# A change to a kernel

A Trainium2 kernel in raw Bass. Each change is traced through the code before it is run; then its result is given, and at the end why.

## The inputs

From the reference program:

~~~python
kernel_name = 'mk_adaln_d1_jaxref_r8_40161d'
_drawn_inputs = setup_inputs
def setup_inputs(seed: int=0):
    np.random.seed(seed)
    _w = jnp.asarray
    def _L0_attn_setup():
        import jax, jax.numpy as jnp
        import numpy as np
        B, L, E, H = (4, 128, 128, 16)
        D = E // H
        SPARSITY = 0.4
        NEG_INF = jnp.float32(-1e+30)
        key = jax.random.key(seed)
        ks = jax.random.split(key, 8)
        s = 0.02
        return {'hidden_states': jax.random.normal(ks[0], (B, L, E), jnp.float32), 'qkv_w': jax.random.normal(ks[1], (3 * E, E), jnp.float32) * s, 'qkv_b': jax.random.normal(ks[2], (3 * E,), jnp.float32) * s, 'r_w1': jax.random.normal(ks[3], (E // 4, E), jnp.float32) * s, 'r_b1': jax.random.normal(ks[4], (E // 4,), jnp.float32) * s, 'r_w2': jax.random.normal(ks[5], (H, E // 4), jnp.float32) * s, 'r_b2': jax.random.normal(ks[6], (H,), jnp.float32) * s}
    _L0_attn_in = _L0_attn_setup()
    def _L0_ffn_setup():
        import jax, jax.numpy as jnp
        import numpy as np
        B, T, D, E = (4, 128, 128, 8)
        HD = 4 * D
        key = jax.random.key(seed)
        k1, k2, k3, k4 = jax.random.split(key, 4)
        std = 0.5 * D ** (-0.5)
        bound = 3.0 ** 0.5 * std
        x = jax.random.normal(k1, (B, T, D), dtype=jnp.float32)
        router_w = jax.random.normal(k2, (E, D), dtype=jnp.float32) * 0.02
        expert_fc = jax.random.uniform(k3, (E, D, HD), dtype=jnp.float32, minval=-bound, maxval=bound)
        expert_proj = jax.random.normal(k4, (E, D, HD), dtype=jnp.float32) * 0.02
        return {'x': x, 'router_w': router_w, 'expert_fc': expert_fc, 'expert_proj': expert_proj}
    _L0_ffn_in = _L0_ffn_setup()
    _L0_c = _w((lambda *s: np.random.randn(*s).astype(np.float32) * 0.05)(1, 128))
    _L0_wmod = _w((lambda *s: np.random.randn(*s).astype(np.float32) * 0.05)(128, 6 * 128) * 128 ** (-0.5))
    _d = {'L0_attn_hidden_states': _L0_attn_in['hidden_states'], 'L0_attn_qkv_w': _L0_attn_in['qkv_w'], 'L0_attn_qkv_b': _L0_attn_in['qkv_b'], 'L0_attn_r_w1': _L0_attn_in['r_w1'], 'L0_attn_r_b1': _L0_attn_in['r_b1'], 'L0_attn_r_w2': _L0_attn_in['r_w2'], 'L0_attn_r_b2': _L0_attn_in['r_b2'], 'L0_ffn_router_w': _L0_ffn_in['router_w'], 'L0_ffn_expert_fc': _L0_ffn_in['expert_fc'], 'L0_ffn_expert_proj': _L0_ffn_in['expert_proj'], 'L0_c': _L0_c, 'L0_wmod': _L0_wmod}
    _x0 = _d['L0_attn_hidden_states']
    _d['L0_attn_hidden_states'] = jax.random.normal(jax.random.fold_in(jax.random.key(seed), 1), (1, 2048, 128), dtype=_x0.dtype)
    del _x0
    return _d
def setup_inputs(seed=0):
    import zlib
    import numpy as np
    out = dict(_drawn_inputs(seed))
    spreads = {}
    factors = {'L0_attn_qkv_w': 8.0,
     'L0_attn_qkv_b': 8.0,
     'L0_attn_r_w1': 8.0,
     'L0_attn_r_b1': 8.0,
     'L0_attn_r_w2': 8.0}
    for name, (base, spread) in spreads.items():
        noise = np.random.default_rng([zlib.crc32(name.encode()), seed]).standard_normal(out[name].shape)
        drawn = base * np.exp(spread * noise) if base else spread * noise
        out[name] = jnp.asarray(drawn.astype(out[name].dtype))
    for name, factor in factors.items():
        out[name] = (out[name] * factor).astype(out[name].dtype)
    return out
~~~

## The kernel

This version passes the check below. Parts that the changes do not touch are left out, as marked.

~~~python
import itertools
from contextlib import ExitStack
import concourse.bass as bass
from concourse import mybir
P = 128
F32 = mybir.dt.float32
BF16 = mybir.dt.bfloat16
FP16 = mybir.dt.float16
I32 = mybir.dt.int32
U32 = mybir.dt.uint32
ALU = mybir.AluOpType
ACT = mybir.ActivationFunctionType
AX = mybir.AxisListType
L = 2048
E = 128
H = 16
D = E // H
KEEP = int(L * 0.4)
NT = L // P
NP = H // 2
# ... lines 21 to 24 left out
BLOCKS = 7
STEPS = 13
# ... lines 27 to 29 left out
PARTS = 3
KROWS = 6 * D
SROWS = KROWS + PARTS
KTCOLS = 7 * P
ROWS = 32
GROUPS = P // ROWS
CODES = GROUPS * BLOCKS
NQ = 4
CHUNK = L // NQ
NCH = NP * NQ
UPC = 16
LEAD = 28
KSTEPS = 7
# ... lines 43 to 48 stand in the diff
    return 2 * s if s < SHARED else 12 if s == SHARED else 2 * (s - SHARED - 1) + 1
def unit_order():
# ... lines 51 to 56 left out
ORDER = unit_order()
NU = len(ORDER)
LAST = [max(u for u in range(NU) if ORDER[u][0] == n) for n in range(NCH)]
def ring_table():
    ring = [("unit", u) for u in range(LEAD)]
    for n in range(NCH):
        for j in range(UPC):
            if j == TURN_AFTER and n % NQ == 1 and n // NQ + 1 < NP:
                ring.append(("turn", n // NQ + 1))
            if LEAD + UPC * n + j < NU:
                ring.append(("unit", LEAD + UPC * n + j))
    return ring
RING_USE = ring_table()
RING_AT = {use: pos for pos, use in enumerate(RING_USE)}
NE = 8
HD = 4 * E
SLOT_TILES = NT + NE - 1
FETCH = 8
NOBODY = float(1 << 20)
ROUNDS = 11
CHUNKS = 8
CT = L // CHUNKS
def constants():
    import numpy as np
    p = np.arange(P)
    cols = {}
    cols["ident"] = np.eye(P)
    cols["same_head"] = (p[:, None] % H == p[None, :] % H)
# ... lines 85 to 94 left out
    add = np.zeros((P, NP, STEPS))
    for i in range(NP):
        add[:, i, :6] = 2 * i
        add[:, i, 7:] = 2 * i + 1
        add[:, i, 6] = np.where(p < REM, 2 * i, np.where(p >= GAP, 2 * i + 1, 1 << 20))
    cols["row_add"] = add.reshape(P, -1)
    cols["shift"] = (np.where(p % H % 2 == 0, 0, GAP) - 1.0 - NOT_KEPT)[:, None]
    holds = ((p < REM) | (p >= GAP))
# ... lines 103 to 108 stand in the diff
    cols["slot_tile"] = np.broadcast_to(np.repeat(np.arange(SLOT_TILES), NE), (P, SLOT_TILES * NE))
    st = np.zeros((ROUNDS + 1, 4))
    for r in range(ROUNDS):
        st[r] = np.arange(4) * (2.0 ** -4) * 4.0 ** -r
    cols["steps"] = np.broadcast_to(st.reshape(1, -1), (P, 4 * (ROUNDS + 1)))
    at, n = {}, 0
    for k, v in cols.items():
# ... lines 116 to 119 left out
def build(nc, x, w_q, w_kv, b_q, b_kv, w_r1, b_r1, w_r2, b_r2, c_col, wmod, w_route, w_fc, w_proj, const, out):
# ... lines 121 to 125 left out
    with ExitStack() as ctx:
        def sb(name, shape, dt=F32):
            return ctx.enter_context(nc.sbuf_tensor(name, shape, dt))
        def ps(name, shape, dt=F32):
            return ctx.enter_context(nc.psum_tensor(name, shape, dt))
        def sem(name):
            return ctx.enter_context(nc.semaphore(name))
        X = sb("X", [P, NT, E])
# ... lines 134 to 148 left out
        ones = sb("ones", [P, P])
# ... lines 150 to 188 left out
        G = sb("G", [P, 2, STEPS, 2 * D])
# ... lines 190 to 192 left out
        VS = sb("VS", [P, 2, STEPS, 32])
        KT = sb("KT", [P, 2, KTCOLS], BF16)
        QS = sb("QS", [P, 2, L], BF16)
# ... lines 196 to 200 left out
        MT = sb("MT", [2 * PARTS * 4, 2, P], BF16)
        PR = sb("PR", [P, KSTEPS, 1024])
        flat = PR[:, :, :].rearrange("p k c -> p (k c)")
        work = flat.rearrange("p (n c) -> p n c", c=CT)
        count_scratch = work[:, 0:3, :]
# ... lines 206 to 211 stand in the diff
        gate = sb("gate", [P, 2, E])
        gsign = sb("gsign", [P, 2, E])
# ... lines 214 to 216 left out
        WROUTE = sb("WROUTE", [P, NE])
        lowerb = sb("lowerb", [P, P], BF16)
# ... lines 219 to 234 stand in the diff
        number16 = sb("number16", [P, NT], FP16)
        in_tile = sb("in_tile", [P, 2, NT, SLOT_TILES], FP16)
        empty = sb("empty", [P, SLOT_TILES])
        owner = sb("owner", [P, SLOT_TILES], I32)
        TE = sb("TE", [P, SLOT_TILES, NE])
# ... lines 240 to 252 left out
        ST = ps("ST", [P, 2, 1024])
        SC = ps("SC", [P, RING, 512])
        OP = ps("OP", [P, 512])
        MP, MI = SC[:, 1, :], SC[:, 2, :]
        def bank(pos):
            return SC[:, pos % RING, :]
        def bank16(pos):
            return SC[:, pos % RING, :].bitcast(BF16)
# ... lines 261 to 267 stand in the diff
            return ST[0:2 * PARTS * 4, (KSTEPS * (n - 1) + 3) % 2, 512:576].bitcast(BF16)
# ... lines 269 to 275 stand in the diff
        ident, same_head, before = cc("ident"), cc("same_head"), cc("before")
        token, row_add, steps = cc("token"), cc("row_add"), cc("steps")
# ... lines 278 to 287 left out
        mt_ready = sem("mt_ready")
        mrow = sem("mrow")
# ... lines 290 to 299 left out
        v_ready = sem("v_ready")
        o_norm = sem("o_norm")
        gathered = sem("gathered")
        k_step = sem("k_step")
        ktr_done = sem("ktr_done")
        prep_ready = sem("prep_ready")
        pv_done = sem("pv_done")
        v_step = sem("v_step")
        rec_ready = sem("rec_ready")
        prepared0 = sem("prepared0")
        gate_ready = sem("gate_ready")
        gated = sem("gated")
# ... lines 312 to 314 left out
        lanes_ready = sem("lanes_ready")
# ... lines 316 to 337 left out
        code_copied = sem("code_copied")
        ktr_odd = sem("ktr_odd")
# ... lines 340 to 345 stand in the diff
        exp_done = sem("exp_done")
        xt2_done = sem("xt2_done")
# ... lines 348 to 378 left out
        tail_step = sem("tail_step")
        xn2_ready = sem("xn2_ready")
        route_done = sem("route_done")
        oh_ready = sem("oh_ready")
# ... lines 383 to 389 left out
        block = ctx.enter_context(nc.Block())
# ... lines 391 to 394 left out
        def _(sp):
            for g in range(4):
                sp.dma_start(X[:, 4 * g:4 * g + 4, :], x_t[:, 4 * g:4 * g + 4, :]).then_inc(x_in[g], 16)
# ... lines 398 to 409 left out
            sp.wait_ge(qparts_out, 16 * PARTS)
            sp.wait_ge(qs_zero, 2)
            def load_q(i):
                for e in range(2):
                    src = q_parts_dram[2 * i + e:2 * i + e + 1, :, :, :].rearrange("h a d l -> (h a d) l")
                    for row, k in ((0, 3), (3, 2), (5, 1)):
                        sp.dma_start(QS[64 * e + D * row:64 * e + D * (row + k), i % 2, :],
                                     src[0:D * k, :]).then_inc([qs_even, qs_odd][i % 2], 16)
# ... lines 418 to 424 stand in the diff
            load_q(0)
            load_q(1)
# ... lines 427 to 431 left out
            for n in range(NCH):
                if n % NQ == 0 and 1 <= n // NQ < NP - 1:
                    sp.wait_ge(st_filled, KSTEPS * n)
# ... lines 435 to 443 left out
            sp.wait_ge(added, 16 * SLOT_TILES)
        @block.gpsimd
        def _(pool):
# ... lines 447 to 449 left out
            nc.gpsimd.memset(VS[:, :, :, :], 0.0).then_inc(pool_step, 1)
            nc.gpsimd.memset(RS[:, :, :], 0.0).then_inc(pool_step, 1)
            nc.gpsimd.memset(G[:, :, :, :], 0.0).then_inc(pool_step, 1)
# ... lines 453 to 484 left out
            def gathers(i, tiles=range(STEPS), fetched=gathered):
                pool.wait_ge(idx_ready, i + 1)
                if i >= 2:
                    pool.wait_ge(v_ready, i)
                    pool.wait_ge(o_norm, 2 * (i - 2))
                for s in tiles:
                    if i >= 2:
                        pool.wait_ge(exp_done, KSTEPS * GATHER_FROM[i] + 2 * s + 1)
                    pool.indirect_dma_start(
                        G[:, i % 2, slot_of(s), :], None, kv_dram,
                        bass.IndirectOffsetOnAxis(ap=idx[:, i, s:s + 1].bitcast(U32), axis=0),
                        bounds_check=L * H - 1, oob_is_err=False).then_inc(fetched, 16)
            def prep(i):
                b = i % 2
                pool.wait_ge(gathered, 16 * (STEPS * i))
                steps_done = 7 * (i - 1)
                k = G[:, b, :, 0:D]
                def rep(ap, n):
                    return ap.rearrange("p s (a d) -> p s a d", a=1).to_broadcast([P, STEPS, n, D])
                def stack(c, n):
                    return KS[:, b, :, D * c:D * (c + n)].rearrange("p s (a d) -> p s a d", a=n)
                nc.gpsimd.tensor_tensor(G[:, b, :, :], G[:, b, :, :], BG[:, i, :, :], ALU.add).then_inc(k_step, 1)
                pool.wait_ge(k_step, steps_done + 1)
                if i >= 2:
                    pool.wait_ge(ktr_done, i - 1)
                nc.gpsimd.tensor_copy(stack(0, 3), rep(k, 3)).then_inc(k_step, 1)
                pool.wait_ge(k_step, steps_done + 2)
                nc.gpsimd.tensor_tensor(KR[:, b, 0, :, :], k, KS[:, b, :, 0:D], ALU.subtract).then_inc(k_step, 1)
                pool.wait_ge(k_step, steps_done + 3)
                nc.gpsimd.tensor_copy(stack(3, 2), rep(KR[:, b, 0, :, :], 2)).then_inc(k_step, 1)
                pool.wait_ge(k_step, steps_done + 4)
                nc.gpsimd.tensor_tensor(KR[:, b, 1, :, :], KR[:, b, 0, :, :], KS[:, b, :, 3 * D:4 * D],
                                        ALU.subtract).then_inc(k_step, 1)
                pool.wait_ge(k_step, steps_done + 5)
                nc.gpsimd.tensor_copy(stack(5, 1), rep(KR[:, b, 1, :, :], 1)).then_inc(k_step, 1)
                pool.wait_ge(k_step, steps_done + 6)
                nc.gpsimd.tensor_copy(RS[0:64, b, 0:64], KS[0:64, b, 12, :]).then_inc(k_step, 1)
                pool.wait_ge(k_step, steps_done + 7)
                nc.gpsimd.tensor_copy(RS[64:128, b, 64:128], KS[64:128, b, 12, :]).then_inc(prep_ready, 1)
            def prep_v(i):
                b = i % 2
                pool.wait_ge(prep_ready, max(i, 1))
                if i >= 1:
                    pool.wait_ge(v_ready, i)
                if i >= 2:
                    pool.wait_ge(pv_done, 4 * NQ * (i - 1))
                nc.gpsimd.tensor_copy(VS[:, b, 0:12:2, 0:D], G[:, b, 0:12:2, D:2 * D]).then_inc(v_step, 1)
                pool.wait_ge(v_step, 3 * i + 1)
                nc.gpsimd.tensor_copy(VS[:, b, 1:12:2, 16:16 + D], G[:, b, 1:12:2, D:2 * D]).then_inc(v_step, 1)
                pool.wait_ge(v_step, 3 * i + 2)
                nc.gpsimd.tensor_copy(VS[0:64, b, 12, 0:D], G[0:64, b, 12, D:2 * D]).then_inc(v_step, 1)
                pool.wait_ge(v_step, 3 * i + 3)
                nc.gpsimd.tensor_copy(VS[64:128, b, 12, 16:16 + D], G[64:128, b, 12, D:2 * D])\
                    .then_inc(v_ready, 1)
            def weighted(i):
                pool.wait_ge(rec_ready, i + 1)
                pool.wait_ge(v_ready, min(i + 3, NP))
                for e in range(2):
                    nc.gpsimd.tensor_tensor(AT[:, :, 2 * D * i + D * e:2 * D * i + D * (e + 1)],
                                            OTS[:, i % 2, :, 16 * e:16 * e + D],
                                            REC[:, i % 2, :, e:e + 1].to_broadcast([P, NT, D]), ALU.mult)\
# ... lines 546 to 555 stand in the diff
                pool.wait_ge(idx_mm, i - AHEAD + 1)
                pool.wait_ge(v_ready, i - 1)
                by_code_of = B1[:, i % AHEAD].rearrange("p t e c -> p (t e) c")
                by_tile = B1[:, i % AHEAD].rearrange("p t e c -> p t (e c)")
                shape = [P, NT * 2, CODES]
                nc.gpsimd.tensor_tensor(by_code_of, key_of[:, i, :, :].rearrange("p t (e a) -> p (t e) a", a=1)
                                        .to_broadcast(shape),
                                        cc("code").rearrange("p (h c) -> p h c", h=1).to_broadcast(shape),
                                        ALU.subtract).then_inc(columns_late, 1)
                pool.wait_ge(columns_late, done + 1)
                nc.gpsimd.tensor_scalar(by_code_of, by_code_of, 0.0, None, ALU.is_equal).then_inc(columns_late, 1)
                pool.wait_ge(columns_late, done + 2)
                nc.gpsimd.tensor_tensor(by_tile, by_tile, token.rearrange("p (t c) -> p t c", c=1)
                                        .to_broadcast([P, NT, 2 * CODES]), ALU.mult).then_inc(columns_late, 1)
            def index(i):
                pool.wait_ge(rows_copied, i - AHEAD + 1)
                pool.wait_ge(v_ready, i)
# ... lines 573 to 618 left out
        def _(act):
# ... lines 620 to 653 left out
            def copy_codes(i):
# ... lines 655 to 657 left out
                nc.scalar.activation(by_code[:, i % 2, :], tokens_of(i)[0], ACT.Copy).then_inc(code_copied, 1)
            def copy_rows(i):
# ... lines 660 to 662 left out
                nc.scalar.activation(rows16[:, :], tokens_of(i)[1], ACT.Copy, scale=float(H)).then_inc(rows_copied, 1)
# ... lines 664 to 668 left out
            def copy_mt(n):
                act.wait_ge(mtr_done, n + 1)
                if n >= 2:
                    act.wait_ge(mrow, 32 * (n - 1))
                nc.scalar.activation(MT[:, n % 2, :], turned_m(n), ACT.Copy).then_inc(mt_ready, 1)
            def copy_kt(i):
                act.wait_ge(ktr_done, i)
                nc.scalar.activation(KT[:, i % 2, :], bank16(RING_AT["turn", i])[:, 0:KTCOLS], ACT.Copy)\
                    .then_inc(kt_ready, 1)
# ... lines 678 to 685 stand in the diff
                if i >= 2:
                    act.wait_ge(o_norm, 2 * (i - 1))
                nc.scalar.activation(OTS[:, i % 2, 4 * c:4 * c + 4, :].rearrange("p t c -> p (t c)"), turned_o(n),
                                     ACT.Copy).then_inc(ot_ready, 1)
            def weights(n, k, weighed):
                act.wait_ge(st_filled, KSTEPS * n + k + 1)
                if n >= 1:
                    act.wait_ge(pv_done, 4 * (n - 1) + weighed)
                cols = 512 if k == 3 else 1024
# ... lines 695 to 706 stand in the diff
                if n >= 1:
                    act.wait_ge(otr_done, n)
                if n + 1 < NCH:
# ... lines 710 to 716 left out
                weights(n, 4, 3)
# ... lines 718 to 723 stand in the diff
                nc.scalar.activation(H2T[:, 512 * g:512 * g + 512], ST[:, g // 2, 512 * (g % 2):512 * (g % 2) + 512],
# ... lines 725 to 740 left out
            def squared_relu(n):
# ... lines 742 to 745 left out
                nc.scalar.activation(RL[:, b, :], SC[:, b, :], ACT.Relu).then_inc(relu_done, 1)
# ... lines 747 to 755 left out
        def _(dve):
# ... lines 757 to 840 left out
            T = candidate[:, ROUNDS, 0:1]
# ... lines 842 to 913 left out
            def prep(tiles, count, landed, first, done):
                dve.wait_ge(landed, 16 * count)
                def rep(ap, n):
                    return ap.rearrange("p s (a d) -> p s a d", a=1).to_broadcast([P, count, n, D])
                def stack(c, n):
                    return KS[:, 0, tiles, D * c:D * (c + n)].rearrange("p s (a d) -> p s a d", a=n)
                k, k1, k2 = G[:, 0, tiles, 0:D], KR[:, 0, 0, tiles, :], KR[:, 0, 1, tiles, :]
                v.tensor_tensor(G[:, 0, tiles, :], G[:, 0, tiles, :], BG[:, 0, tiles, :], ALU.add).then_inc(k_first, 1)
                dve.wait_ge(k_first, first + 1)
                v.tensor_copy(stack(0, 3), rep(k, 3)).then_inc(k_first, 1)
                dve.wait_ge(k_first, first + 2)
                v.tensor_tensor(k1, k, KS[:, 0, tiles, 0:D], ALU.subtract).then_inc(k_first, 1)
                dve.wait_ge(k_first, first + 3)
                v.tensor_copy(stack(3, 2), rep(k1, 2)).then_inc(k_first, 1)
                dve.wait_ge(k_first, first + 4)
                v.tensor_tensor(k2, k1, KS[:, 0, tiles, 3 * D:4 * D], ALU.subtract).then_inc(k_first, 1)
                dve.wait_ge(k_first, first + 5)
                v.tensor_copy(stack(5, 1), rep(k2, 1)).then_inc(done, 1)
# ... lines 932 to 938 left out
            v.tensor_copy(KT[0:64, 0, :], SC[0:64, 1, :].bitcast(BF16)[:, 0:KTCOLS]).then_inc(kt_even, 1)
# ... lines 940 to 945 left out
            def split_max(n, step):
                part = NMB.rearrange("p (e a t w) -> p e a t w", e=2, a=PARTS, w=2)[:, :, :, :, 1]
                if step == 0:
                    dve.wait_ge(s_reduced, LAST[n] + 1)
                    if n >= 1:
                        dve.wait_ge(mtr_done, n)
                    v.tensor_reduce(NM[:, :, 0, :], tile_max[:, n % 2, :].rearrange("p (t e f) -> p e t f", e=2, f=2),
                                    AX.X, ALU.max, negate=True).then_inc(m_chain, 1)
                elif step == 1:
                    dve.wait_ge(m_chain, 2 * n + 1)
                    v.tensor_tensor(NM[:, :, 1, :], NM[:, :, 0, :], part[:, :, 0, :], ALU.subtract).then_inc(m_chain, 1)
                else:
                    dve.wait_ge(m_chain, 2 * n + 2)
                    v.tensor_tensor(NM[:, :, 2, :], NM[:, :, 1, :], part[:, :, 1, :], ALU.subtract).then_inc(m_split, 1)
# ... lines 960 to 963 left out
                v.reciprocal(REC[:, i % 2, :, :], OTS[:, i % 2, :, D::16]).then_inc(rec_ready, 1)
# ... lines 965 to 976 stand in the diff
                if n in LIST_BESIDE:
                    onehot(LIST_BESIDE[n])
                units(min(first + 3, NU), min(first + 10, NU))
# ... lines 980 to 982 left out
                if n == NCH - 2:
                    for step in range(PARTS):
                        split_max(NCH - 1, step)
            early_heads, last_heads = slice(0, E - 2 * D), slice(E - 2 * D, E)
            dve.wait_ge(gated, 4)
# ... lines 988 to 994 stand in the diff
                ts = slice(4 * g, 4 * g + 4)
                dve.wait_ge(ot_ready, NCH - NQ + g + 1)
                v.reciprocal(REC[:, 1, ts, :], OTS[:, 1, ts, D::16]).then_inc(tail_step, 1)
                dve.wait_ge(tail_step, next_tail())
                for e in range(2):
                    c0 = E - 2 * D + D * e
                    v.tensor_tensor(AT[:, ts, c0:c0 + D], OTS[:, 1, ts, 16 * e:16 * e + D],
                                    REC[:, 1, ts, e:e + 1].to_broadcast([P, 4, D]), ALU.mult).then_inc(tail_step, 1)
                    last = next_tail()
                dve.wait_ge(tail_step, last)
                v.tensor_tensor(GAT[:, ts, last_heads], AT[:, ts, last_heads],
                                gate[:, 0:1, last_heads].to_broadcast([P, 4, 2 * D]), ALU.mult).then_inc(tail_step, 1)
                dve.wait_ge(tail_step, next_tail())
# ... lines 1008 to 1016 left out
            def normalize2(g):
                dve.wait_ge(std2_ready, g + 1)
                v.reciprocal(rstd[:, 4 * g:4 * g + 4], std[:, 4 * g:4 * g + 4]).then_inc(tail_step, 1)
                dve.wait_ge(tail_step, next_tail())
# ... lines 1021 to 1031 left out
            def bc(ap):
                return ap.rearrange("p (t a) -> p t a", a=1).to_broadcast([P, NT, NE])
            LG = OP[:, 0:NT * NE]
            v.tensor_reduce(LM[:, 0, :], te(LG), AX.X, ALU.max).then_inc(tail_dve, 1)
            dve.wait_ge(tail_dve, 1)
            v.tensor_tensor(te(LE[:, 0, :]), te(LG), bc(LM[:, 0, :]), ALU.subtract).then_inc(tail_dve, 1)
            dve.wait_ge(exp2_done, 1)
            v.tensor_reduce(LM[:, 1, :], te(LE[:, 1, :]), AX.X, ALU.add).then_inc(tail_step, 1)
            dve.wait_ge(tail_step, next_tail())
            v.reciprocal(LM[:, 2, :], LM[:, 1, :]).then_inc(tail_step, 1)
            dve.wait_ge(tail_step, next_tail())
            v.tensor_tensor(te(LE[:, 2, :]), te(LE[:, 1, :]), bc(LM[:, 2, :]), ALU.mult).then_inc(tail_step, 1)
            dve.wait_ge(tail_step, next_tail())
            v.tensor_reduce(LM[:, 3, :], te(LE[:, 2, :]), AX.X, ALU.max).then_inc(tail_step, 1)
            dve.wait_ge(tail_step, next_tail())
            v.tensor_tensor(te(LE[:, 3, :]), te(LE[:, 2, :]), bc(LM[:, 3, :]), ALU.is_equal).then_inc(tail_step, 1)
            dve.wait_ge(tail_step, next_tail())
            expert = cc("expert").rearrange("p (e t) -> p t e", e=NE)
            v.tensor_tensor(te(LE[:, 4, :]), te(LE[:, 3, :]), expert, ALU.mult).then_inc(tail_step, 1)
# ... lines 1051 to 1122 stand in the diff
            v.tensor_reduce(TEF[:, :], TE[:, :, :], AX.X, ALU.add).then_inc(tail_step, 1)
            dve.wait_ge(tail_step, next_tail())
            v.tensor_scalar(TEI[:, 0:SLOT_TILES], TEF[:, :], NE - 1.0, None, ALU.min).then_inc(tile_ready, 1)
            dve.wait_ge(owner_done, 1)
            v.tensor_scalar(empty[:, :], OWNER, 0.0, NOBODY, ALU.is_equal, ALU.mult).then_inc(tail_step, 1)
            dve.wait_ge(tail_step, next_tail())
            v.scalar_tensor_tensor(owner[:, :], OWNER, -1.0, empty[:, :], ALU.add, ALU.add).then_inc(owner_ready, 1)
# ... lines 1130 to 1144 left out
            def result(n):
                dve.wait_ge(down_done, n + 1)
                v.tensor_tensor(YS[:, n, :], ST[:, n % 2, 0:E], gate[:, 1, :], ALU.mult).then_inc(y_gated, 1)
# ... lines 1148 to 1162 left out
        def _(pe):
            mm = nc.tensor.matmul
# ... lines 1165 to 1187 left out
            def kv(n):
                if n >= 2:
                    pe.wait_ge(kv_ready, n - 1)
                to = [OP[:, :], MI][n % 2]
# ... lines 1192 to 1250 left out
            def ring(use):
# ... lines 1252 to 1256 left out
                kind, number = RING_USE[pos - RING]
                if kind == "turn":
                    pe.wait_ge(kt_ready, number)
                else:
                    pe.wait_ge(s_reduced, number + 1)
                return bank(pos)
            def score_unit(u):
                n, qt, f, e = ORDER[u]
                i, c = n // NQ, n % NQ
                if c == 0 and i >= 1 and ORDER[u - 1][0] == n - 1:
                    pe.wait_ge([qs_even, qs_odd][i % 2], 96 * (i // 2 + 1))
                    pe.wait_ge(kt_ready, i)
                to = ring(("unit", u))
                rows = slice(64 * e, 64 * e + KROWS)
                q = QS[rows, i % 2, CHUNK * c + P * qt:CHUNK * c + P * (qt + 1)]
                if f == 0:
                    last = mm(to[:, 0:410], q, KT[rows, i % 2, 0:410], start=True, stop=True)
                elif e == 0:
                    last = mm(to[:, 0:409], q, KT[rows, i % 2, 410:KEEP], start=True, stop=True)
                else:
                    mm(to[:, 0:358], q, KT[rows, i % 2, 410:768], start=True, stop=True)
                    last = mm(to[:, 358:409], q, KT[rows, i % 2, 768 + GAP:KTCOLS], start=True, stop=True)
                last.then_inc(s_filled, 1)
            def turn_k(i):
                to = bank16(RING_AT["turn", i])
                pe.wait_ge(prep_ready, i)
                ring(("turn", i))
                for k in range(6):
                    nc.tensor.transpose(to[:, P * k:P * k + P], KS[:, i % 2, 2 * k:2 * k + 2, :].rearrange("p s c -> p (s c)"),
                                        identb[:, :])
                nc.tensor.transpose(to[:, 6 * P:7 * P], RS[:, i % 2, :], identb[:, :]).then_inc(ktr_done, 1)
# ... lines 1288 to 1300 stand in the diff
                if first:
                    if at_step >= 2:
                        pe.wait_ge(exp_done, at_step - 1)
# ... lines 1304 to 1309 left out
                    if k == 5 and n + 1 < NCH:
                        pe.wait_ge(mt_ready, n + 2)
                    if n == 0 and k == 1:
                        pe.wait_ge(mt_ready, 1)
# ... lines 1314 to 1319 left out
            def weigh(n, steps_, first=False):
                i = n // NQ
                pe.wait_ge(exp_done, KSTEPS * n + max(steps_) + 1)
                if first:
                    pe.wait_ge(v_ready, i + 1)
                    if n >= 1:
                        pe.wait_ge(o_copied, n)
# ... lines 1327 to 1332 left out
            def weigh_shared(n):
                i = n // NQ
                pe.wait_ge(exp_done, KSTEPS * n + 4)
# ... lines 1336 to 1339 left out
            pe.wait_ge(prepared0, 1)
            for k in range(6):
                nc.tensor.transpose(SC[0:64, 1, :].bitcast(BF16)[:, P * k:P * k + P], KS[:, 0, 2 * k, :], identb[:, :])
            nc.tensor.transpose(SC[0:64, 1, :].bitcast(BF16)[:, 6 * P:7 * P], RS[:, 0, 0:64], identb[:, :])\
# ... lines 1344 to 1362 stand in the diff
                def unit():
                    if units:
                        score_unit(units.pop(0))
                pe.wait_ge(mrow, 32 * (n + 1))
                for k in range(KSTEPS):
                    e = 1 - ORDER[units[0]][3] if units else 0
# ... lines 1369 to 1388 stand in the diff
                        if n >= 1:
                            weigh(n - 1, (5, 6))
# ... lines 1391 to 1396 stand in the diff
                    if k == 5:
                        weigh_shared(n)
                weigh(n, (2, 4))
# ... lines 1400 to 1406 stand in the diff
                    last = mm(OP[:, NE * t:NE * t + NE], H2T[:, P * t:P * t + P], WROUTE[:, :], start=True, stop=True)
                last.then_inc(route_done, 1)
# ... lines 1409 to 1417 left out
            pe.wait_ge(oh_ready, 1)
            mm(OP[:, 0:P], lowerb[:, :], OHB[:, :], start=True, stop=True)
            mm(OP[:, P:2 * P], onesb[:, :], OHB[:, :], start=True, stop=True).then_inc(rank_done, 1)
            for t in range(NT):
                pe.wait_ge(lanes_ready, 2 + t // 8)
                last = mm(SC[:, 2, 0:SLOT_TILES], at_lane[:, t, :], in_tile[:, 1, t, :], start=(t == 0), stop=(t == NT - 1))
            last.then_inc(owner_done, 1)
            def turn_rows(n):
# ... lines 1426 to 1428 left out
                nc.tensor.transpose(ST[:, n % 2, 512:512 + P], HS[:, n % NT, 0:E], ident).then_inc(hst_done, 1)
# ... lines 1430 to 1466 left out
def kernel(**inputs):
# ... lines 1468 to 1474 left out
    arrays = {
# ... lines 1476 to 1481 left out
        "b_r1": np.tile(g["L0_attn_r_b1"], 4).reshape(P, 1),
        "w_r2": np.tile(g["L0_attn_r_w2"].T, (4, 1)),
        "b_r2": np.tile(g["L0_attn_r_b2"], CHUNKS).reshape(P, 1),
# ... lines 1485 to 1499 left out
~~~

## The check

Each version is built for the chip and then run in the instruction-level simulator with its race detector on. The run must end, and the outputs must be finite and agree with the reference within bounds. A version can fail by a data race, a semaphore race, a deadlock, NaN or inf, wrong values, a read of memory that it has not written, or a refusal by the build. The simulator fills memory that was never written with NaN and refuses most reads of bytes that still belong to an earlier tile.

## Change 1, to the kernel above

~~~diff
--- before.py
+++ after.py
@@ -43,6 +43,8 @@
 RING = 3
 GATHER_FROM = [0, 0, 0] + [NQ * (i - 2) + 1 for i in range(3, NP)]
 TURN_AFTER = 7
+VALUES_AFTER = 4
+ODD_AFTER, ODD_TURN_AFTER = 7, 9
 AHEAD = 5
 LIST_BESIDE = {NQ * (i - 3) + 3: i for i in range(AHEAD, NP)}
 def slot_of(s):
@@ -103,6 +105,7 @@
     cols["holds"] = holds[:, None]
     cols["sum_groups"] = (p[:, None] % 32 == np.arange(32)[None, :])
     cols["number"] = P * np.arange(NT)[None, :] + p[:, None] + 1
+    cols["block"] = np.broadcast_to(P * np.arange(SLOT_TILES), (P, SLOT_TILES))
     cols["lane"] = np.broadcast_to(np.arange(P), (P, P))
     cols["lower"] = (p[:, None] < p[None, :])
     cols["expert"] = np.broadcast_to(np.repeat(np.arange(NE), NT) - NE, (P, NE * NT))
@@ -206,6 +209,7 @@
         SG, SE, W1, W2, W3, W4, W5 = [work[:, 3 + n, :] for n in range(7)]
         place_int, lo_int, key_int = [work[:, 10 + n, :].bitcast(I32) for n in range(3)]
         OS = sb("OS", [P, 512])
+        SUMS = sb("SUMS", [P, P])
         OTS = sb("OTS", [P, 2, NT, 32])
         REC = sb("REC", [P, 2, NT, 2])
         AT = XN
@@ -219,16 +223,14 @@
         onesb = sb("onesb", [P, P], BF16)
         LM = sb("LM", [P, 4, NT])
         LE = sb("LE", [P, 6, P])
-        OH = sb("OH", [P, NE, NT])
         OHB = sb("OHB", [P, NE * NT], BF16)
-        TOT = sb("TOT", [P, NE, NT])
         CUM = sb("CUM", [P, 1 + NE * NT])
         EN = sb("EN", [P, 6, NE])
-        ENI = sb("ENI", [P, 2, NE], I32)
         SLB = sb("SLB", [P, NE, NT])
         SLC = sb("SLC", [P, NE, NT])
         slotF = sb("slotF", [P, NT])
-        slot_int = sb("slot_int", [P, 3, NT], I32)
+        full = sb("full", [P, NE, NT])
+        slot_int = sb("slot_int", [P, 2, NT], I32)
         slot16 = sb("slot16", [P, 2, NT], FP16)
         lane16 = sb("lane16", [P, P], FP16)
         tile16 = sb("tile16", [P, SLOT_TILES], FP16)
@@ -261,7 +263,7 @@
         def tokens_of(i):
             if i >= AHEAD:
                 n = NQ * (i - 3) + 3
-                return (ST[0:2 * CODES, (KSTEPS * n + 3) % 2, 768:768 + 2 * ROWS],
+                return (ST[0:2 * CODES, (KSTEPS * n + 3) % 2, 832:832 + 2 * ROWS],
                         ST[:, (KSTEPS * (n + 1) + 3) % 2, 896:896 + STEPS])
             return SC[0:2 * CODES, [0, 2][i % 2], 0:2 * ROWS], [OP[:, 0:STEPS], ST[:, 0, 0:STEPS]][i % 2]
         def turned_m(n):
@@ -269,7 +271,11 @@
         def turned_o(n):
             if n == NCH - 1:
                 return SC[:, 0, 0:P]
-            return ST[:, (KSTEPS * (n + 1) + 3) % 2, 640:640 + P]
+            return ST[:, (KSTEPS * (n + 1) + 3) % 2, 704:704 + P]
+        def summed(n):
+            if n == NCH - 1:
+                return SC[:, 1, 0:P]
+            return ST[:, (KSTEPS * (n + 1) + 3) % 2, 576:576 + P]
         def cc(name):
             a, b = at[name]
             return C[:, a:b]
@@ -340,6 +346,8 @@
         kt_odd = sem("kt_odd")
         mtr_done = sem("mtr_done")
         kt_ready = sem("kt_ready")
+        sum_done = sem("sum_done")
+        sum_copied = sem("sum_copied")
         otr_done = sem("otr_done")
         o_copied = sem("o_copied")
         ot_ready = sem("ot_ready")
@@ -418,7 +426,7 @@
             def m_rows(n):
                 c = n % NQ
                 sp.wait_ge(mt_ready, n + 1)
-                for e in range(2):
+                for e in range(2 if n else 1):
                     dst = QS[64 * e + KROWS:64 * e + SROWS, n // NQ % 2, CHUNK * c:CHUNK * (c + 1)]
                     sp.dma_start(dst.rearrange("a (t q) -> a t q", q=P), MT[12 * e:12 * e + 12, n % 2, :])\
                         .then_inc(mrow, 16)
@@ -546,10 +554,11 @@
                         .then_inc(o_norm, 1)
             gathers(0, range(EARLY), gathered_early)
             gathers(0, range(EARLY, STEPS), gathered_late)
-            gathers(1)
-            prep(1)
+            gathers(1, range(VALUES_AFTER))
             pool.wait_ge(prepared0, 2)
             prep_v(0)
+            gathers(1, range(VALUES_AFTER, STEPS))
+            prep(1)
             prep_v(1)
             def columns(i):
                 done = 3 * (i - AHEAD)
@@ -678,8 +687,13 @@
             def copy_o(n):
                 act.wait_ge(pv_done, 4 * (n + 1))
                 if n >= 1:
+                    act.wait_ge(sum_done, n)
+                nc.scalar.activation(OS[:, :], OP[:, :], ACT.Copy).then_inc(o_copied, 1)
+            def copy_sum(n):
+                act.wait_ge(sum_done, n + 1)
+                if n >= 1:
                     act.wait_ge(otr_done, n)
-                nc.scalar.activation(OS[:, :], OP[:, :], ACT.Copy).then_inc(o_copied, 1)
+                nc.scalar.activation(SUMS[:, :], summed(n), ACT.Copy).then_inc(sum_copied, 1)
             def copy_ot(n):
                 i, c = n // NQ, n % NQ
                 act.wait_ge(otr_done, n + 1)
@@ -695,12 +709,17 @@
                 nc.scalar.activation(PR[:, k, 0:cols], ST[:, (KSTEPS * n + k) % 2, 0:cols], ACT.Exp,
                                      scale=float(D) ** -0.5).then_inc(exp_done, 1)
             copy_mt(0)
+            act.wait_ge(mt_ready, 1)
+            act.dma_start(QS[64 + KROWS:64 + SROWS, 0, 0:CHUNK].rearrange("a (t q) -> a t q", q=P), MT[12:24, 0, :])\
+                .then_inc(mrow, 16)
             for n in range(NCH):
                 weights(n, 0, 1)
                 weights(n, 1, 1)
                 if n >= 1:
                     copy_o(n - 1)
                 weights(n, 2, 3)
+                if n >= 1:
+                    copy_sum(n - 1)
                 if n % NQ == 1 and n // NQ + 1 < NP:
                     copy_kt(n // NQ + 1)
                 weights(n, 3, 2)
@@ -718,6 +737,7 @@
                 weights(n, 5, 4)
                 weights(n, 6, 4)
             copy_o(NCH - 1)
+            copy_sum(NCH - 1)
             copy_ot(NCH - 1)
             def turned2(g):
                 act.wait_ge(xt2_done, g + 1)
@@ -965,12 +985,15 @@
             def units(first, last):
                 for u in range(first, last):
                     maximum(u)
-                    for n in range(NCH):
+                    if u == LAST[0]:
+                        for step in range(PARTS):
+                            split_max(0, step)
+                    for n in range(1, NCH):
                         if 0 <= u - LAST[n] - 1 < PARTS:
                             split_max(n, u - LAST[n] - 1)
-            units(0, 11)
+            units(0, ODD_AFTER)
             prep(slice(1, 12, 2), STEPS - EARLY, gathered_late, 7, prepared0)
-            units(11, LEAD)
+            units(ODD_AFTER, LEAD)
             for n in range(NCH):
                 first = LEAD + UPC * n
                 units(min(first, NU), min(first + 3, NU))
@@ -988,7 +1011,7 @@
             v.tensor_tensor(X2[:, :, early_heads], GAT[:, :, early_heads], X[:, :, early_heads], ALU.add)\
                 .then_inc(x2_ready, 1)
             next_tail = itertools.count(1).__next__
-            for to, name in ((lane16, "lane"), (number16, "number"), (tile16, "code")):
+            for to, name in ((lane16, "lane"), (number16, "number"), (tile16, "block")):
                 v.tensor_copy(to[:, :], cc(name)[:, 0:to.shape[1]]).then_inc(tail_step, 1)
                 dve.wait_ge(tail_step, next_tail())
             def last_pair(g):
@@ -1051,72 +1074,68 @@
             dve.wait_ge(tail_step, next_tail())
             v.tensor_reduce(slotF[:, :], te(LE[:, 4, :]), AX.X, ALU.min).then_inc(tail_step, 1)
             dve.wait_ge(tail_step, next_tail())
-            v.tensor_tensor(OH[:, :, :].rearrange("p e t -> p t e"), expert, bc(slotF[:, :]), ALU.is_equal)\
-                .then_inc(tail_step, 1)
-            dve.wait_ge(tail_step, next_tail())
-            v.tensor_copy(OHB[:, :], OH[:, :, :].rearrange("p e t -> p (e t)")).then_inc(oh_ready, 1)
+            one_of = OHB[:, :].rearrange("p (e t) -> p e t", t=NT)
+            v.tensor_tensor(one_of.rearrange("p e t -> p t e"), expert, bc(slotF[:, :]), ALU.is_equal)\
+                .then_inc(oh_ready, 1)
             dve.wait_ge(rank_done, 1)
             RANK = OP[:, 0:P]
             OWNER = SC[:, 2, 0:SLOT_TILES]
-            v.tensor_copy(TOT[:, :, :].rearrange("p e t -> p (e t)"), OP[:, P:2 * P]).then_inc(tail_step, 1)
-            dve.wait_ge(tail_step, next_tail())
-            v.tensor_tensor_scan(CUM[:, 1:], ones[:, 0:NE * NT], TOT[:, :, :].rearrange("p e t -> p (e t)"), 0.0,
-                                 ALU.mult, ALU.add).then_inc(tail_step, 1)
-            dve.wait_ge(tail_step, next_tail())
             ends = CUM[:, NT::NT]
             starts = CUM[:, 0:NE * NT:NT]
+            v.tensor_tensor_scan(CUM[:, 1:], ones[:, 0:NE * NT], OP[:, P:2 * P], 0.0, ALU.mult, ALU.add)\
+                .then_inc(tail_step, 1)
+            dve.wait_ge(tail_step, next_tail())
             v.tensor_tensor(EN[:, 0, :], ends, starts, ALU.subtract).then_inc(tail_step, 1)
-            dve.wait_ge(tail_step, next_tail())
-            v.tensor_scalar(EN[:, 1, :], EN[:, 0, :], P - 1.0, None, ALU.add).then_inc(tail_step, 1)
-            dve.wait_ge(tail_step, next_tail())
-            v.tensor_copy(ENI[:, 0, :], EN[:, 1, :]).then_inc(tail_step, 1)
-            dve.wait_ge(tail_step, next_tail())
-            v.tensor_single_scalar(ENI[:, 1, :], ENI[:, 0, :], 7, ALU.logical_shift_right).then_inc(tail_step, 1)
-            dve.wait_ge(tail_step, next_tail())
-            v.tensor_copy(EN[:, 2, :], ENI[:, 1, :]).then_inc(tail_step, 1)
+            v.tensor_tensor(SLB[:, :, :].rearrange("p e t -> p (e t)"), CUM[:, 0:NE * NT], RANK, ALU.add)\
+                .then_inc(tail_step, 1)
+            dve.wait_ge(tail_step, next_tail())
+            next_tail()
+            v.tensor_tensor(full[:, :, :], EN[:, 0, :].rearrange("p (e a) -> p e a", a=1).to_broadcast([P, NE, NT]),
+                            cc("block")[:, 0:NT].rearrange("p (a k) -> p a k", a=1).to_broadcast([P, NE, NT]),
+                            ALU.is_gt).then_inc(tail_step, 1)
+            dve.wait_ge(tail_step, next_tail())
+            v.tensor_reduce(EN[:, 2, :], full[:, :, :], AX.X, ALU.add).then_inc(tail_step, 1)
             dve.wait_ge(tail_step, next_tail())
             v.tensor_tensor_scan(EN[:, 3, :], ones[:, 0:NE], EN[:, 2, :], 0.0, ALU.mult, ALU.add)\
                 .then_inc(tail_step, 1)
-            dve.wait_ge(tail_step, next_tail())
-            v.tensor_tensor(EN[:, 4, :], EN[:, 3, :], EN[:, 2, :], ALU.subtract).then_inc(tail_step, 1)
-            dve.wait_ge(tail_step, next_tail())
-            v.scalar_tensor_tensor(EN[:, 5, :], EN[:, 4, :], float(P), starts, ALU.mult, ALU.subtract)\
+            v.scalar_tensor_tensor(EN[:, 4, :], EN[:, 2, :], -float(P), starts, ALU.mult, ALU.subtract)\
                 .then_inc(tail_step, 1)
-            dve.wait_ge(tail_step, next_tail())
-            v.tensor_tensor(SLB[:, :, :].rearrange("p e t -> p (e t)"), CUM[:, 0:NE * NT], RANK, ALU.add)\
+            next_tail()
+            dve.wait_ge(tail_step, next_tail())
+            v.scalar_tensor_tensor(EN[:, 5, :], EN[:, 3, :], float(P), EN[:, 4, :], ALU.mult, ALU.add)\
                 .then_inc(tail_step, 1)
             dve.wait_ge(tail_step, next_tail())
             v.tensor_tensor(SLC[:, :, :], SLB[:, :, :],
                             EN[:, 5, :].rearrange("p (e a) -> p e a", a=1).to_broadcast([P, NE, NT]), ALU.add)\
                 .then_inc(tail_step, 1)
             dve.wait_ge(tail_step, next_tail())
-            v.tensor_tensor(SLB[:, :, :], SLC[:, :, :], OH[:, :, :], ALU.mult).then_inc(tail_step, 1)
-            dve.wait_ge(tail_step, next_tail())
-            v.tensor_reduce(slotF[:, :], SLB[:, :, :].rearrange("p e t -> p t e"), AX.X, ALU.add)\
+            v.tensor_tensor(SLB[:, :, :], SLC[:, :, :], one_of, ALU.mult).then_inc(tail_step, 1)
+            dve.wait_ge(tail_step, next_tail())
+            v.tensor_reduce(slot_int[:, 0, :], SLB[:, :, :].rearrange("p e t -> p t e"), AX.X, ALU.add)\
                 .then_inc(tail_step, 1)
             dve.wait_ge(tail_step, next_tail())
-            v.tensor_copy(slot_int[:, 0, :], slotF[:, :]).then_inc(tail_step, 1)
-            dve.wait_ge(tail_step, next_tail())
             v.tensor_single_scalar(slot_int[:, 1, :], slot_int[:, 0, :], P - 1, ALU.bitwise_and).then_inc(tail_step, 1)
             dve.wait_ge(tail_step, next_tail())
-            v.tensor_single_scalar(slot_int[:, 2, :], slot_int[:, 0, :], 7, ALU.logical_shift_right).then_inc(tail_step, 1)
-            dve.wait_ge(tail_step, next_tail())
-            v.tensor_copy(slot16[:, :, :], slot_int[:, 1:3, :]).then_inc(tail_step, 1)
-            dve.wait_ge(tail_step, next_tail())
-            v.tensor_tensor(in_tile[:, 0, :, :], tile16[:, :].rearrange("p (a s) -> p a s", a=1)
-                            .to_broadcast([P, NT, SLOT_TILES]),
-                            slot16[:, 1, :].rearrange("p (t a) -> p t a", a=1).to_broadcast([P, NT, SLOT_TILES]),
-                            ALU.is_equal).then_inc(tail_step, 1)
-            dve.wait_ge(tail_step, next_tail())
-            v.tensor_tensor(in_tile[:, 1, :, :], in_tile[:, 0, :, :],
-                            number16[:, :].rearrange("p (t a) -> p t a", a=1).to_broadcast([P, NT, SLOT_TILES]),
-                            ALU.mult).then_inc(lanes_ready, 1)
-            for half in range(2):
+            v.tensor_copy(slot16[:, 0, :], slot_int[:, 1, :]).then_inc(tail_step, 1)
+            v.tensor_tensor(slot16[:, 1, :], slot_int[:, 0, :], slot_int[:, 1, :], ALU.subtract).then_inc(tail_step, 1)
+            dve.wait_ge(tail_step, next_tail())
+            def lanes(half):
                 ts = slice(8 * half, 8 * half + 8)
                 v.tensor_tensor(at_lane[:, ts, :], lane16[:, :].rearrange("p (a q) -> p a q", a=1)
                                 .to_broadcast([P, 8, P]),
                                 slot16[:, 0, ts].rearrange("p (t a) -> p t a", a=1).to_broadcast([P, 8, P]),
                                 ALU.is_equal).then_inc(lanes_ready, 1)
+            lanes(0)
+            dve.wait_ge(tail_step, next_tail())
+            v.tensor_tensor(in_tile[:, 0, :, :], tile16[:, :].rearrange("p (a s) -> p a s", a=1)
+                            .to_broadcast([P, NT, SLOT_TILES]),
+                            slot16[:, 1, :].rearrange("p (t a) -> p t a", a=1).to_broadcast([P, NT, SLOT_TILES]),
+                            ALU.is_equal).then_inc(tail_step, 1)
+            dve.wait_ge(tail_step, next_tail())
+            v.tensor_tensor(in_tile[:, 1, :, :], in_tile[:, 0, :, :],
+                            number16[:, :].rearrange("p (t a) -> p t a", a=1).to_broadcast([P, NT, SLOT_TILES]),
+                            ALU.mult).then_inc(lanes_ready, 1)
+            lanes(1)
             v.tensor_tensor(TE[:, :, :], cc("slot_tile").rearrange("p (s e) -> p s e", e=NE),
                             EN[:, 3:4, :].to_broadcast([P, SLOT_TILES, NE]), ALU.is_ge).then_inc(tail_step, 1)
             dve.wait_ge(tail_step, next_tail())
@@ -1288,13 +1307,17 @@
             def turn_m(n):
                 pe.wait_ge(m_split, n + 1)
                 nc.tensor.transpose(turned_m(n), NMB[:, 1::2], identb[:, :]).then_inc(mtr_done, 1)
-            def turn_o(n, tiles):
+            def sum_groups(n):
                 pe.wait_ge(o_copied, n + 1)
-                for t in tiles:
-                    last = mm(turned_o(n)[:, 32 * t:32 * t + 32], OS[:, P * t:P * t + P], cc("sum_groups"),
+                if n + 1 < NCH:
+                    pe.wait_ge(exp_done, KSTEPS * (n + 1) + 2)
+                for t in range(4):
+                    last = mm(summed(n)[32 * t:32 * t + 32, :], cc("sum_groups"), OS[:, P * t:P * t + P],
                               start=True, stop=True)
-                if tiles[-1] == 3:
-                    last.then_inc(otr_done, 1)
+                last.then_inc(sum_done, 1)
+            def turn_o(n):
+                pe.wait_ge(sum_copied, n + 1)
+                nc.tensor.transpose(turned_o(n), SUMS[:, :], ident).then_inc(otr_done, 1)
             def scores(n, k, e, first):
                 i, c = n // NQ, n % NQ
                 at_step = KSTEPS * n + k
@@ -1344,19 +1367,21 @@
                 .then_inc(ktr_even, 1)
             pe.wait_ge(kt_even, 1)
             pe.wait_ge(qs_even, 96)
-            for u in range(12):
+            for u in range(ODD_TURN_AFTER):
                 score_unit(u)
             pe.wait_ge(prepared0, 2)
             for k in range(6):
                 nc.tensor.transpose(OP[64:128, :].bitcast(BF16)[:, P * k:P * k + P], KS[:, 0, 2 * k + 1, :], identb[:, :])
             nc.tensor.transpose(OP[64:128, :].bitcast(BF16)[:, 6 * P:7 * P], RS[:, 0, 64:128], identb[:, :])\
                 .then_inc(ktr_odd, 1)
+            for u in range(ODD_TURN_AFTER, 12):
+                score_unit(u)
             pe.wait_ge(kt_odd, 1)
-            for u in range(12, LAST[0] + 5):
+            for u in range(12, LAST[0] + 3):
                 score_unit(u)
             pe.wait_ge(q_ready, 4 * PARTS)
             turn_m(0)
-            for u in range(LAST[0] + 5, LEAD):
+            for u in range(LAST[0] + 3, LEAD):
                 score_unit(u)
             for n in range(NCH):
                 units = [u for u in range(LEAD + UPC * n, LEAD + UPC * n + UPC) if u < NU]
@@ -1369,20 +1394,21 @@
                     if k == 3:
                         scores(n, k, 0, True)
                         unit()
-                        if n >= 1:
-                            turn_o(n - 1, (0, 1))
                         unit()
-                        if n >= 1:
-                            turn_o(n - 1, (2, 3))
                         if n in LIST_BESIDE:
+                            pe.wait_ge(sum_copied, n)
                             index_mm(LIST_BESIDE[n])
                         if n - 1 in LIST_BESIDE:
+                            pe.wait_ge(sum_copied, n)
                             row_to_partition(LIST_BESIDE[n - 1])
-                        if n + 1 < NCH:
-                            turn_m(n + 1)
                         continue
                     scores(n, k, e, True)
                     unit()
+                    if k == 4:
+                        if n >= 1:
+                            turn_o(n - 1)
+                        if n + 1 < NCH:
+                            turn_m(n + 1)
                     scores(n, k, 1 - e, False)
                     unit()
                     if k == 1:
@@ -1391,6 +1417,8 @@
                         unit()
                     if k == 2 and n % NQ == 1 and n // NQ + 1 < NP:
                         turn_k(n // NQ + 1)
+                    if k == 2 and n >= 1:
+                        sum_groups(n - 1)
                     if k == 4:
                         weigh(n, (0, 1), first=True)
                         unit()
@@ -1400,7 +1428,8 @@
                 unit()
                 assert not units
             weigh(NCH - 1, (5, 6))
-            turn_o(NCH - 1, (0, 1, 2, 3))
+            sum_groups(NCH - 1)
+            turn_o(NCH - 1)
             def route(g):
                 pe.wait_ge(h2_ready, g + 1)
                 for t in range(4 * g, 4 * g + 4):
~~~

### Trace

1. Hunks in order.
 - New constants `VALUES_AFTER = 4`, `ODD_AFTER, ODD_TURN_AFTER = 7, 9`, and a constant column `block`.
 - New SBUF `SUMS`, `full`. `OH`, `TOT`, `ENI` go and `slot_int` shrinks.
 - ST columns: `tokens_of` moves to 832, `turned_o` to 704, and new `summed` takes 576:704 (SC bank 1 for the last chunk).
 - New semaphores `sum_done`, `sum_copied`.
 - SP `m_rows(0)` issues one DMA and ACT issues the other, both on `mrow`.
 - Pool start: `gathers(1, range(4))`, wait `prepared0`, `prep_v(0)`, the remaining gathers, `prep(1)`, `prep_v(1)`.
 - ACT: `copy_o` waits `sum_done`; `copy_sum` is added.
 - DVE: `split_max(0)` is pulled forward, the odd prep comes after 7 units, and the routing arithmetic is shortened.
 - PE: `sum_groups` plus a transposing `turn_o`; `turn_m` moves to k == 4; the odd key turn comes after 9 units.

2. ST columns beside step 3. `turned_m` takes 512:576 (128 bf16 are 64 words), `summed` 576:704, `turned_o` 704:832, tokens 832:896 (64 columns), and the row result 896:909. They are disjoint. `sum_groups(n-1)` runs in chunk n after k == 2 and waits `exp_done` at 7n+2, so step 1, the last to fill this slot with 1024 columns, has been read. Step 3 writes only columns 0:512, the other bank. This closes.

3. Could PE write that bank while ACT reads `summed`? `index_mm` and `row_to_partition` are preceded by `pe.wait_ge(sum_copied, n)`. `turn_o(n-1)` waits `sum_copied` n, and `turn_m(n+1)` follows it in PE order. This closes. The ordering of ACT's read of `turned_o` against `turn_m` rests partly on lines left out (710 to 716).

4. Arithmetic of the new `turn_o`. Each matmul gives `sum_groups.T @ OS[:, 128t:128t+128]`, a 32 x 128 result at partitions 32t. The four outputs sit in four quadrants, which the Trainium skill's PSUM page treats as separate zero regions. The transpose then puts query on partitions and 32t+c on columns, the same layout the old `turned_o` had. It closes.

5. `mrow`: the SP half adds 16 and the ACT half adds 16, giving 32 for chunk 0. Could `m_rows(1)` fill PE's wait for 32? It needs `mt_ready` 2, hence `turn_m(1)`, which PE issues after `pe.wait_ge(mrow, 32 * (n + 1))` at n = 0. It cannot. The ACT DMA also needs the zeroed QS: `mt_ready` 1 follows `turn_m(0)`, which follows `pe.wait_ge(qs_even, 96)`, whose DMAs SP issued after `qs_zero`. Ordered.

6. DVE and PE start. DVE reduces units 0 to 6 and then preps the odd tiles. PE issues units 0 to 8; unit 8 in a ring of three needs unit 5 reduced, which is done. PE then waits `prepared0` 2, which DVE gives without needing unit 9. `turn_m(0)` after LAST[0]+2 needs `m_split` 1, given after `maximum(LAST[0])`. No cycle here.

7. ACT in chunk n waits `otr_done` n after `weights(n, 3, 2)` and before `weights(n, 4, 3)`. PE reaches `turn_o(n-1)` after `scores(n, 4, e, True)`, which waits `exp_done` at 7n+3, met by step 2. `turn_o` needs `sum_copied` n, and `copy_sum(n-1)` comes before `weights(n, 3, 2)`. No cycle.

8. Pool start. What does `prep_v(0)` wait for? Its body is untouched by the diff: `pool.wait_ge(prep_ready, max(i, 1))`. At i = 0 that is `prep_ready >= 1`. The increment is the last line of Pool's `prep(i)`: `nc.gpsimd.tensor_copy(RS[64:128, b, 64:128], ...).then_inc(prep_ready, 1)`. Before the change, `prep(1)` stood ahead of `prep_v(0)`, so the wait was met. Now the queue is `gathers(1, range(4))`, wait `prepared0` 2, `prep_v(0)`, the remaining gathers, `prep(1)`. The wait for `prep_ready` 1 stands ahead of the only printed instruction that raises it, in the same in-order stream.

9. Could something else raise `prep_ready` first? DVE's prep of pair 0 ends in `.then_inc(done, 1)`, with `done` being `prepared0` in its printed odd-tile call. PE's `turn_k(i)` waits `prep_ready` i before reading `KS[:, i % 2]` of pair i. `turn_k(1)` therefore takes value 1 to mean `prep(1)` finished; an earlier increment from elsewhere would release it, and every later turn, one pair early. The count fits exactly one increment per `prep(i)`, i from 1. Lines 453 to 484 of Pool are left out, but an increment there would contradict this numbering.

10. Consequence. Pool stops at `prep_ready >= 1`. `v_ready` stays 0 and `prep(1)` never issues. PE goes on through chunk 0 until `weigh(0, (0, 1), first=True)`, where `pe.wait_ge(v_ready, i + 1)` needs 1. `pv_done` then stays 0, ACT and DVE stall behind PE as well, and SP's final wait on `added` is never met. This holds on every schedule.

11. Routing tail. `block` values reach 22 * 128 = 2816, multiples of 128 and exact in fp16. `slot_int - (slot_int & 127)` is the tile base, compared with `block`. The count of k with size > 128k equals the ceiling of size/128; with NT = 16 it covers 2048 tokens. EN[5] = 128*cumulative - 128*count - starts, as before. The paired issues each call `next_tail()` twice, and `lanes(0)` sits between the wait for the copy into `slot16[:, 0]` and the next one. `lanes_ready` reaches 1 (`lanes(0)`), 2 (`in_tile`), 3 (`lanes(1)`), matching PE's `2 + t // 8`. `tensor_reduce` into int32 is a 4-byte output of whole numbers; the Trainium skill does not say it is refused, so a small build risk stays.

12. Weighing. The layout and handshakes of the new sum path hold, as does the routing arithmetic. The fault met first is the self-wait in Pool: `prep_v(0)` needs an increment that `prep(1)`, now behind it, supplies. It is certain and early. The forecast is a deadlock.

Verdict before the run: it deadlocks (chance of passing: 4 in 100).

### Result

The version was refused by the build.

~~~text
ValueError: Not accumulating in float32! This might be a precision bug. Fix or silence `with nc.allow_low_precision(reason=...):`
  line 1526, in kernel: build(nc, *args)
  line 775, in build: @block.vector
  line 1114, in _: v.tensor_reduce(slot_int[:, 0, :], SLB[:, :, :].rearrange("p e t -> p t e"), AX.X, ALU.add)\
~~~

## Trying a fix

The build refuses the `tensor_reduce` at line 1114 for not accumulating in float32; lines 1526 and 775 only lead to it. The change made it write `slot_int[:, 0, :]`, declared I32, where the old code reduced into the F32 `slotF` and then copied. Step 11 noted a small build risk there but let the line stand. No other printed reduce writes an integer tile. The repair can sum in float32 and convert separately: `slotF` is free, because `rank_done` follows `oh_ready`, whose instruction last read it. The refusal hides step 8's deadlock: `prep_v(0)` waits for `prep_ready` 1, which `prep(1)`, now behind it, raises. Pair 0 is already covered by `prepared0` 2, so the wait belongs only to later pairs; reordering the calls would undo the early `prep_v(0)`.

~~~diff
--- before.py
+++ after.py
@@ -532,6 +532,6 @@
             def prep_v(i):
                 b = i % 2
-                pool.wait_ge(prep_ready, max(i, 1))
                 if i >= 1:
+                    pool.wait_ge(prep_ready, i)
                     pool.wait_ge(v_ready, i)
                 if i >= 2:
@@ -1112,6 +1112,8 @@
             v.tensor_tensor(SLB[:, :, :], SLC[:, :, :], one_of, ALU.mult).then_inc(tail_step, 1)
             dve.wait_ge(tail_step, next_tail())
-            v.tensor_reduce(slot_int[:, 0, :], SLB[:, :, :].rearrange("p e t -> p t e"), AX.X, ALU.add)\
+            v.tensor_reduce(slotF[:, :], SLB[:, :, :].rearrange("p e t -> p t e"), AX.X, ALU.add)\
                 .then_inc(tail_step, 1)
+            dve.wait_ge(tail_step, next_tail())
+            v.tensor_copy(slot_int[:, 0, :], slotF[:, :]).then_inc(tail_step, 1)
             dve.wait_ge(tail_step, next_tail())
             v.tensor_single_scalar(slot_int[:, 1, :], slot_int[:, 0, :], P - 1, ALU.bitwise_and).then_inc(tail_step, 1)
~~~

The reduce now writes float32, and the added copy takes its own `tail_step` increment and `next_tail()`, so later counts stay aligned. `prep_v(0)` needs only `prepared0` 2, and `v_ready` and `v_step` keep their numbering. The zeroing of `VS` before `prep_v(0)` likely rests on a wait in lines 453 to 484. The PE block has not yet been built, and races around the new `summed` columns remain possible, so passing is likely but not sure. Chance of passing: 73 in 100.

The patched version failed with a data race.

~~~text
RaceCondition: Serialization hazard (Pool instruction with Q7 core 4 reading SBUF partitions 64-79 then Pool instruction with Q7 core 0 reading SBUF partitions 64-79): the earlier instruction completes at semaphore $124 >= 64 and engine Pool has only waited for $124 >= 0 when the current instruction issues; two Q7 cores both reading, or both writing, the same 16 SBUF partitions at the same time can corrupt data and hang the Pool engine (seen on trn2 hardware). Make the Pool engine wait for the earlier instruction's completion before it issues the current one.
Earlier instruction:
[cut]
~~~

### A second try, on top of the first

The build now passes and the run reaches Pool compute, so the first fault is gone; this race shows in the reordering that the refusal hid. The excerpt is cut before it names either instruction. A count of 64 that Pool never waited for fits `gathered` after `gathers(1, range(VALUES_AFTER))`, four increments of 16. The later instruction is then likely the last copy of `prep_v(0)`: it starts at partition 64, so core 0 serves 64-79 there, which core 4 serves for a gather reading `idx`. Formerly `prep(1)` waited for all gathers first; the first patch rightly dropped `prep_ready`, but nothing replaced that ordering. Pool must wait for 64 itself. The same slip follows: the remaining gathers start behind that copy without `v_ready` 1, a wait that `gathers` makes only for later pairs.

~~~diff
--- before.py
+++ after.py
@@ -557,5 +557,7 @@
             gathers(1, range(VALUES_AFTER))
             pool.wait_ge(prepared0, 2)
+            pool.wait_ge(gathered, 16 * VALUES_AFTER)
             prep_v(0)
+            pool.wait_ge(v_ready, 1)
             gathers(1, range(VALUES_AFTER, STEPS))
             prep(1)
~~~

Only the first four gathers of pair 1 can have raised `gathered` at the wait for 64, and later increments follow it in Pool order. `v_ready` 1 comes from the copy just issued, so neither wait closes a cycle. `prep(1)` still waits for 208, and `prep_v(1)` for `prep_ready` 1, so their copies at partition 64 stay separated. The main risk is a hidden race in the new summing path on PE and ACT, or in the moved DVE preparation. Chance of passing: 74 in 100.

The patched version passed the check.

The run confirms the two patches together; the patched version was not run on a chip. They cure the refusal and the race, and the wait said to cause the deadlock is gone. No run tested the `v_ready` wait or the `prep_ready` edit alone. Given up are the folded conversion and some overlap of `prep_v(0)` with pair 1's gathers. "No other printed reduce writes an integer tile" assumes dtypes of `NM` and `TEF`, whose declarations are left out.

## Why change 1 failed

The builder tests the dtype that a `tensor_reduce` with `ALU.add` writes, not whether its values are whole. The rule comes from its own message. Before the change, `slotF` kept the sum in float32 and `tensor_copy` made the integer afterwards.

The second fault has a separate rule. The Q7 cores of a Pool compute instruction are counted from the operand's start partition, so a copy on `[64:128]` and an access that starts at partition 0 serve the same 16 partitions with different cores. Pool program order does not hold one back for the other; where both read or both write those partitions, Pool has to know the earlier one complete, by a wait or an explicit drain. Before the change, all gathers of pair 1 had finished inside `prep(1)`, and its last copy was awaited through `prep_ready`, before `prep_v(0)` began. The excerpt is cut before it names the two instructions; that they are a gather of pair 1 and the last copy of `prep_v(0)` is inferred from the count of 64, the cores and the partitions.

On a chip. The build refuses this version, so no program exists and nothing reaches a chip.

The trace in hindsight. Step 11 met the refused line and left only "a small build risk". The removed lines, a float32 reduction followed by `tensor_copy`, were the place to weigh it. That the values are whole numbers does not bear on a test of dtype.

Step 12 also ranked wrongly: a refusal by the build comes before any deadlock at run time.

Steps 8 to 10 found a separate fault on the printed lines, which no run tested alone; it stands only if no left-out line raises `prep_ready`. They read `max(i, 1)` as a count only. For pair 0 that wait stood behind `prep(1)`, whose wait for `gathered` kept the gathers of pair 1 apart from the copy at partition 64. The first try likewise took `prepared0` 2 as cover enough: it covers the data of pair 0, not the Q7 cores. The patched version orders both sides of `prep_v(0)` again.

To carry over. When a change folds a dtype conversion into a `tensor_reduce` with `ALU.add`, check the output's dtype: unless `nc.allow_low_precision` silences the test, this builder refuses such a `tensor_reduce` that does not accumulate in float32, here one into int32, even for exact whole numbers, and does so before any run-time fault can show. When Pool work is reordered, ask also which Q7 cores each wait kept apart.
